# A change to a kernel

A Trainium2 kernel in Tile for eight cores. Each change is traced through the code before it is run; then its result is given, and at the end why.

## The inputs

From the reference program:

~~~python
kernel_name = 'mk_vit_tower_d1_tok_img1024_r4_26cbeb'
~~~

The reference program's inputs, by name, type and shape, before any split over the cores:

~~~text
x: bfloat16 [32, 3, 112, 112]
L0_tok_W: bfloat16 [256, 768]
L0_tok_b: bfloat16 [256]
L0_attn_w_attn: bfloat16 [256, 768]
L0_attn_w_proj: bfloat16 [256, 256]
L0_attn_lambda_q1: bfloat16 [8]
L0_attn_lambda_q2: bfloat16 [8]
L0_attn_lambda_k1: bfloat16 [8]
L0_attn_lambda_k2: bfloat16 [8]
L0_attn_gamma: bfloat16 [16]
L0_ffn_Wg: bfloat16 [16, 256]
L0_ffn_We_gate: bfloat16 [16, 128, 256]
L0_ffn_We_up: bfloat16 [16, 128, 256]
L0_ffn_We_down: bfloat16 [16, 256, 128]
L0_ffn_Ws_gate: bfloat16 [512, 256]
L0_ffn_Ws_up: bfloat16 [512, 256]
L0_ffn_Ws_down: bfloat16 [256, 512]
L0_ffn_Wsg: bfloat16 [1, 256]
~~~

## The kernel

This version passes the check below.

~~~python
import ml_dtypes
import numpy as np
import concourse.bass as bass
import concourse.tile as tile
from concourse import mybir
from concourse.kernels.custom_comms.mesh import tile_mesh_allgather_device
F32 = mybir.dt.float32
I32 = mybir.dt.int32
BF = mybir.dt.bfloat16
ACT = mybir.ActivationFunctionType
ALU = mybir.AluOpType
AX = mybir.AxisListType
PS = bass.MemoryType.PSUM
NEG = -1.0e30
LN_EPS = 1e-5
def input_shard_spec():
    return {"x": (("core_a", "core_b", "hbm"), None, None, None)}
def _tables():
    idn = np.eye(128, dtype=np.float32)
    hm = np.zeros((128, 4), np.float32)
    for p in range(128):
        hm[p, (p % 32) // 8] = 0.125
    i2 = np.zeros((128, 128), np.float32)
    mask_s = np.zeros((128, 49), np.float32)
    mask_t = np.zeros((128, 49), np.float32)
    negi = np.zeros((128, 98), np.float32)
    for h in (0, 64):
        for t in range(49):
            i2[h + t, t] = 1.0
            i2[h + t, 64 + t] = 1.0
            mask_s[h + t, t + 1:] = NEG
            mask_t[h + t, :t] = NEG
    for i in range(2):
        for t in range(49):
            negi[64 * i + t, 49 * i + t] = -1.0
    esel = np.zeros((128, 8, 49), np.float32)
    for r in range(4):
        for cj in range(8):
            esel[32 * r + cj, cj, :] = 1.0
    ta = np.concatenate([idn, hm], axis=1)
    tb = np.concatenate([i2, mask_s, mask_t, negi, esel.reshape(128, -1)], axis=1)
    return ta.astype(ml_dtypes.bfloat16), tb.astype(ml_dtypes.bfloat16)
RSEED = float(0x5F3759DF - (1 << 22))
def kernel(tc, ins, outs):
    nc = tc.nc
    out = outs[0]
    tab_a, tab_b = _tables()
    ta_d = nc.inline_tensor(tab_a, "tab_a")
    tb_d = nc.inline_tensor(tab_b, "tab_b")
    nosync = mybir.DependencyInfo(mybir.DependencyClass.NoSync, mybir.DependencyReason.DATA)
    with (
        tc.tile_pool(name="const", bufs=1) as cp,
        tc.tile_pool(name="wk", bufs=1) as wk,
        tc.tile_pool(name="rot", bufs=2) as rot,
        tc.tile_pool(name="hps", bufs=1, space=PS) as hps,
        tc.tile_pool(name="sps", bufs=2, space=PS) as sps,
        tc.tile_pool(name="bps", bufs=2, space=PS) as bps,
    ):
        def big(name, dt=F32):
            n = 512 if dt == F32 else 1024
            return bps.tile([128, 2, n], dt, name=name, tag="big")
        def sm(name):
            return sps.tile([128, 512], F32, name=name, tag="sm")
        xin = cp.tile([84, 1792], BF, name="xin")
        xsrc = ins["x"].rearrange("b c (g y) w -> (b c g) (y w)", g=7)
        nc.sync.dma_start(out=xin[:, 0:896], in_=xsrc[:, 0:896])
        nc.sync.dma_start(out=xin[:, 896:1792], in_=xsrc[:, 896:1792])
        ta = cp.tile([128, 132], BF, name="ta")
        nc.scalar.dma_start(out=ta[:], in_=ta_d[:, :])
        idb = ta[:, 0:128]
        wt = cp.tile([128, 6, 256], BF, name="wt")
        nc.sync.dma_start_transpose(out=wt[:], in_=ins["L0_tok_W"][:, :])
        brow = cp.tile([1, 256], BF, name="brow")
        nc.scalar.dma_start(out=brow[:], in_=ins["L0_tok_b"][:].rearrange("(o d) -> o d", o=1))
        wqkv = cp.tile([128, 2, 768], BF, name="wqkv")
        nc.scalar.dma_start(out=wqkv[:], in_=ins["L0_attn_w_attn"].rearrange("(k p) n -> p k n", p=128))
        lv = cp.tile([128, 4, 8], BF, name="lv")
        for i, k in enumerate(("lambda_q1", "lambda_q2", "lambda_k1", "lambda_k2")):
            nc.gpsimd.dma_start(out=lv[:, i, :], in_=ins["L0_attn_" + k][:].rearrange("(o d) -> o d", o=1).to_broadcast([128, 8]))
        tb = cp.tile([128, tab_b.shape[1]], BF, name="tb")
        nc.gpsimd.dma_start(out=tb[:], in_=tb_d[:, :])
        i2 = tb[:, 0:128]
        mask_s = tb[:, 128:177]
        mask_t = tb[:, 177:226]
        negi = tb[:, 226:324]
        esel = tb[:, 324:716].rearrange("p (c m) -> p c m", c=8)
        wproj = cp.tile([128, 2, 256], BF, name="wproj")
        wpv = ins["L0_attn_w_proj"].rearrange("(c r q) n -> c q r n", c=2, r=2)
        for c in range(2):
            nc.gpsimd.dma_start(out=wproj[64 * c:64 * c + 64], in_=wpv[c])
        gam = cp.tile([128, 1], BF, name="gam")
        with nc.allow_non_contiguous_dma(reason="16-value gamma and 256-value gate row"):
            nc.gpsimd.dma_start(out=gam[:, :], in_=ins["L0_attn_gamma"][:].rearrange("(o d u) -> o d u", o=1, u=1).to_broadcast([8, 16, 1]))
            wgt = cp.tile([128, 2, 32], BF, name="wgt")
            nc.gpsimd.dma_start(out=wgt[:, :, 16:17], in_=ins["L0_ffn_Wsg"].rearrange("o (k p) -> p k o", p=128))
        NE = 20
        wg = cp.tile([128, 2, NE * 128], BF, name="wg")
        wu = cp.tile([128, 2, NE * 128], BF, name="wu")
        wd = cp.tile([128, NE, 256], BF, name="wd")
        nc.sync.dma_start_transpose(out=wgt[:, :, 0:16], in_=ins["L0_ffn_Wg"][:, :])
        nc.sync.dma_start_transpose(out=wg[:, :, 2048:2560], in_=ins["L0_ffn_Ws_gate"][:, :])
        nc.sync.dma_start_transpose(out=wu[:, :, 2048:2560], in_=ins["L0_ffn_Ws_up"][:, :])
        nc.sync.dma_start_transpose(out=wd[:, 16:20, :], in_=ins["L0_ffn_Ws_down"][:, :])
        for q in range(4):
            e0 = 4 * q
            nc.sync.dma_start_transpose(out=wg[:, :, 512 * q:512 * q + 512], in_=ins["L0_ffn_We_gate"][e0:e0 + 4].rearrange("e h d -> (e h) d"))
            nc.sync.dma_start_transpose(out=wu[:, :, 512 * q:512 * q + 512], in_=ins["L0_ffn_We_up"][e0:e0 + 4].rearrange("e h d -> (e h) d"))
            nc.sync.dma_start_transpose(out=wd[:, e0:e0 + 4, :].rearrange("p e d -> p (e d)"), in_=ins["L0_ffn_We_down"][e0:e0 + 4].rearrange("e d h -> (e d) h"))
        nc.scalar.preload_act_table_set("natural_log_exp_and_others")
        warm = cp.tile([128, 512], BF, name="warm")
        nc.vector.memset(warm[:], 0.0)
        ones = cp.tile([1, 128], BF, name="ones")
        nc.vector.memset(ones[:], 1.0)
        epsb = cp.tile([128, 1], F32, name="epsb")
        nc.vector.memset(epsb[:, 0:1], LN_EPS)
        xh = wk.tile([128, 2, 4, 64], BF, name="xh")
        xl = wk.tile([128, 2, 4, 64], BF, name="xl")
        nc.gpsimd.memset(xh[:], 0.0)
        nc.gpsimd.memset(xl[:], 0.0)
        vaug = wk.tile([128, 2, 16, 32], F32, name="vaug")
        nc.gpsimd.memset(vaug[:], 0.0)
        nc.gpsimd.memset(vaug[:, :, :, 16:17], 1.0)
        msb = [wk.tile([128, 2, 32], BF, name=f"msb{u}") for u in range(4)]
        for m in msb:
            nc.gpsimd.memset(m[:], 0.0)
        sqs = [wk.tile([98, 8, 17], F32, name=f"sq{u}") for u in range(4)]
        for q_ in sqs:
            nc.gpsimd.memset(q_[:, :, 16:17], 8.0e-5)
        nwarm = [0]
        def warm_hb(n):
            for _ in range(n):
                nc.tensor.matmul(hb[1][:, 256:512], warm[:, 0:128], warm[:, 0:256], start=False, stop=True, skip_group_check=True)
        def keep_warm(n, dst=None):
            if dst is None:
                nwarm[0] += 1
                dst = big(f"wps{nwarm[0]}")[:, 0, :]
            for _ in range(n):
                nc.tensor.matmul(dst, warm[:, 0:128], warm[:, 0:dst.shape[-1]], start=True, stop=True, skip_group_check=True)
        with tc.manual_schedule(engines={mybir.EngineType.PE}):
            keep_warm(6)
            xps = [sps.tile([128, 1024], BF, name=f"xps{h}", tag="sm") for h in range(2)]
            xr = wk.tile([84, 7, 16, 16], BF, name="xr")
            xiv = xin[:].rearrange("p (y g w) -> p g y w", y=16, g=7)
            for h in range(2):
                xl_ = nc.vector.tensor_copy(xr[:, :, 8 * h:8 * h + 8, :], xiv[:, :, 8 * h:8 * h + 8, :])
            for h in range(2):
                for gx in range(7):
                    src = xr[:, gx, 8 * h:8 * h + 8, :].rearrange("p y w -> p (y w)")
                    nc.tensor.transpose(xps[h][:, 84 * gx:84 * gx + 84], src, idb[0:84, 0:84])
            keep_warm(2)
            pat = wk.tile([128, 2, 3, 4, 49], BF, name="pat")
            for p in range(2):
                for h in range(2):
                    for b in (2 * p, 2 * p + 1):
                        src = xps[h][:, 0:588].rearrange("p (x b c g) -> p b c g x", x=7, b=4, c=3)[:, b]
                        dst = pat[:, h, :, b].rearrange("p c (g x) -> p c g x", g=7)
                        if h == 0:
                            pc_ = nc.vector.tensor_copy(dst, src)
                        else:
                            nc.scalar.copy(dst, src)
            idf = cp.tile([128, 128], F32, name="idf")
            ic = nc.vector.tensor_copy(idf[:], idb)
            hmask = cp.tile([128, 4], F32, name="hmask")
            hc = nc.vector.tensor_copy(hmask[:], ta[:, 128:132])
            for x_ in (ic, hc):
                tc.add_manual_dep(x_.ins, pc_.ins.name, nosync, reason="after patches")
            hb = [hps.tile([128, 512], F32, name=f"hb{p}") for p in range(2)]
            for p in range(2):
                for h in range(2):
                    for c in range(3):
                        nc.tensor.matmul(hb[p][0:98, 0:256], pat[:, h, c, 2 * p:2 * p + 2, :].rearrange("q b t -> q (b t)"), wt[:, 2 * c + h, :],
                                         start=(h == 0 and c == 0), stop=False, skip_group_check=True)
                nc.tensor.matmul(hb[p][0:98, 0:256], ones[:, 0:98], brow[:], start=False, stop=True, skip_group_check=True)
            keep_warm(3)
        def rsqrt_col(v, scale, bias, nm):
            n = v.shape[0]
            hv = rot.tile([n, 1], F32, name=f"hv{nm}")
            nc.vector.tensor_scalar(hv[:], v, 0.5 * scale, 0.5 * bias, op0=ALU.mult, op1=ALU.add)
            y = rot.tile([n, 3], F32, name=f"ry{nm}")
            b = rot.tile([n, 2], F32, name=f"rb{nm}")
            nc.vector.tensor_scalar(y[:, 0:1].bitcast(I32), hv[:].bitcast(I32), -0.5, RSEED, op0=ALU.mult, op1=ALU.add)
            for i in range(2):
                yi = y[:, i:i + 1]
                nc.vector.tensor_scalar(b[:, i:i + 1], yi, yi, hv[:], op0=ALU.mult, op1=ALU.mult)
                nc.vector.scalar_tensor_tensor(y[:, i + 1:i + 2], b[:, i:i + 1], 1.5, yi, op0=ALU.subtract, op1=ALU.mult)
            return y[:, 2:3]
        exps = []
        lns = {}
        def ln_stats(nm, p, on_act):
            st = rot.tile([98, 6], F32, name=f"st{nm}{p}")
            nc.vector.bn_stats(st[:], hb[p][0:98, 0:256])
            mv = rot.tile([98, 2], F32, name=f"mv{nm}{p}")
            nc.vector.bn_aggr(mv[:], st[:])
            if on_act:
                lv_ = rot.tile([98, 2], F32, name=f"lv{nm}{p}")
                nc.scalar.activation(lv_[:, 0:1], mv[:, 1:2], ACT.Ln, bias=epsb[0:98, 0:1])
                exps.append(nc.scalar.activation(lv_[:, 1:2], lv_[:, 0:1], ACT.Exp, scale=-0.5))
                rs = lv_[:, 1:2]
            else:
                rs = rsqrt_col(mv[:, 1:2], 1.0, LN_EPS, f"{nm}{p}")
            lns[nm, p] = (mv, rs)
        def ln_apply(nm, p):
            mv, rs = lns[nm, p]
            xn = wk.tile([98, 256], F32, name=f"xn{nm}{p}")
            for k in range(2):
                nc.vector.tensor_scalar(xn[:, 128 * k:128 * k + 128], hb[p][0:98, 128 * k:128 * k + 128], mv[:, 0:1], rs, op0=ALU.subtract, op1=ALU.mult)
            return xn
        kt = [wk.tile([128, 2, 98], F32, name=f"kt{p}") for p in range(2)]
        qsb = [wk.tile([128, 2, 98], F32, name=f"qsb{p}") for p in range(2)]
        qbd = [wk.tile([128, 2, 4, 98], F32, name=f"qbd{p}") for p in range(2)]
        qks, vpss = [None] * 2, [None] * 2
        def ln_t(p, wu_):
            xn = ln_apply("a", p)
            xt = sm(f"xt{p}")
            keep_warm(wu_, xt[:])
            for k in range(2):
                nc.tensor.transpose(xt[:, 98 * k:98 * k + 98], xn[:, 128 * k:128 * k + 128], idf[0:98, 0:98])
            sv = xt[:, 0:196].rearrange("q (k i t) -> q k i t", k=2, i=2)
            hv = xh[:, :, 2 * p:2 * p + 2, 0:49]
            nc.scalar.copy(hv, sv)
            nc.vector.tensor_tensor(xl[:, :, 2 * p:2 * p + 2, 0:49], sv, hv, op=ALU.subtract)
        def qk_mm(p, lo, wu_=0):
            if not lo:
                qks[p] = sm(f"qk{p}")
                keep_warm(wu_, qks[p][:])
            qkv = qks[p][:, 0:392].rearrange("q (z c t) -> q z c t", z=2, c=2)
            src = xl if lo else xh
            for z in (0, 1):
                for c in range(2):
                    for k in range(2):
                        nc.tensor.matmul(qkv[:, z, c], wqkv[:, k, 256 * z + 128 * c:256 * z + 128 * c + 128],
                                         src[:, k, 2 * p:2 * p + 2, 0:49], start=(not lo and k == 0 and z == 0 and c == 0), stop=lo, skip_group_check=True)
            if lo:
                nc.scalar.copy(qsb[p][:], qkv[:, 0])
                nc.scalar.copy(kt[p][:], qkv[:, 1])
                for j in range(4):
                    if j != 2:
                        nc.vector.tensor_scalar(qbd[p][:, :, j, :], qsb[p][:], hmask[:, j:j + 1], None, op0=ALU.mult)
                    else:
                        nc.scalar.mul(qbd[p][:, :, j, :], qsb[p][:], hmask[:, j:j + 1])
        def v_mm(p, lo, wu_=0):
            if not lo:
                vpss[p] = sm(f"vps{p}")
                keep_warm(wu_, vpss[p][:])
            src = xl if lo else xh
            for k in range(2):
                nc.tensor.matmul(vpss[p][:, 0:256], src[:, k, 2 * p:2 * p + 2, :].rearrange("q i t -> q (i t)"),
                                 wqkv[:, k, 512:768], start=(not lo and k == 0), stop=lo, skip_group_check=True)
            if lo:
                nc.scalar.copy(vaug[:, p, :, 0:16], vpss[p][:, 0:256].rearrange("q (n d) -> q n d", d=16))
        nlam = cp.tile([128, 1], F32, name="nlam")
        gam4 = cp.tile([128, 1], F32, name="gam4")
        def consts(after):
            lp = cp.tile([128, 2, 8], F32, name="lp")
            a = nc.vector.tensor_tensor(lp[:], lv[:, 0:2, :], lv[:, 2:4, :], op=ALU.mult)
            g = nc.vector.tensor_scalar(gam4[:], gam[:], 3.2, None, op0=ALU.mult)
            for x in (a, g):
                tc.add_manual_dep(x.ins, after.ins.name, nosync, reason="late constants")
            ls = cp.tile([128, 2], F32, name="ls")
            nc.vector.tensor_reduce(ls[:], lp[:], axis=AX.X, op=ALU.add)
            le = cp.tile([128, 2], F32, name="le")
            exps.append(nc.scalar.activation(le[:], ls[:], ACT.Exp))
            nc.vector.tensor_scalar(nlam[:], le[:, 1:2], le[:, 0:1], 0.2, op0=ALU.subtract, op1=ALU.subtract)
        sts, pts, opss, o2s, maxs = {}, {}, {}, {}, {}
        def mask_mm(dst, mask):
            for rl in range(2):
                nc.tensor.matmul(dst[:, rl, 0:392], i2[64 * rl:64 * rl + 49, :],
                                 mask[64 * rl:64 * rl + 49, :].unsqueeze(1).to_broadcast([49, 8, 49]),
                                 start=True, stop=False, skip_group_check=True)
        def scores(us, ut):
            if us is not None:
                sb = big(f"sb{us}")
                mask_mm(sb, mask_s)
            if ut is not None:
                st = sts[ut] = big(f"st{ut}")
                mask_mm(st, mask_t)
            for c in range(2):
                if ut is not None:
                    p, rr = divmod(ut, 2)
                    for i in range(2):
                        for rl in range(2):
                            r = 2 * rr + rl
                            tok = slice(49 * i, 49 * i + 49)
                            nc.tensor.matmul(st[64 * i:64 * i + 49, rl, 196 * c:196 * c + 196],
                                             kt[p][32 * r:32 * r + 32, c, tok], qbd[p][32 * r:32 * r + 32, c, :, tok],
                                             start=False, stop=False, skip_group_check=True)
                if us is not None:
                    p, rr = divmod(us, 2)
                    for j in range(4):
                        for i in range(2):
                            for rl in range(2):
                                r = 2 * rr + rl
                                tok = slice(49 * i, 49 * i + 49)
                                cj = 4 * c + j
                                nc.tensor.matmul(sb[64 * i:64 * i + 49, rl, 49 * cj:49 * cj + 49],
                                                 qbd[p][32 * r:32 * r + 32, c, j, tok], kt[p][32 * r:32 * r + 32, c, tok],
                                                 start=False, stop=True, skip_group_check=True)
            if us is not None:
                maxs[us] = nc.vector.tensor_reduce(msb[us][:, :, 0:8], sb[:, :, 0:392].rearrange("p r (h s) -> p r h s", h=8),
                                                   axis=AX.X, op=ALU.max)
        mtss = {}
        def neg_max(u):
            rr = u % 2
            st = sts[u]
            for rl in range(2):
                r = 2 * rr + rl
                nc.tensor.matmul(st[32 * r:32 * r + 32, 0, 392:490], msb[u][:, rl, :], negi, start=False, stop=True, skip_group_check=True)
            mts = mtss[u] = rot.tile([128, 98], BF, name=f"mts{u}", tag="mts")
            nc.scalar.copy(mts[64 * rr:64 * rr + 64, :], st[64 * rr:64 * rr + 64, 0, 392:490])
        def softmax_t(u):
            rr = u % 2
            st, mts = sts[u], mtss[u]
            for cj in range(8):
                for i in range(2):
                    for rl in range(2):
                        r = 2 * rr + rl
                        nc.tensor.matmul(st[64 * i:64 * i + 49, rl, 49 * cj:49 * cj + 49],
                                         esel[32 * r:32 * r + 32, cj, :], mts[32 * r:32 * r + 32, 49 * i:49 * i + 49],
                                         start=False, stop=True, skip_group_check=True)
            pt = wk.tile([128, 2, 8, 49], F32, name=f"pt{u}")
            exps.append(nc.scalar.activation(pt[:].rearrange("p r h t -> p r (h t)"), st[:, :, 0:392], ACT.Exp))
            pts[u] = pt
        ots = {}
        def pv(u, warmups=0):
            p, rr = divmod(u, 2)
            pt = pts[u]
            if u >= 2:
                ob = big(f"ops{u}")
                ops = [ob[:, i, :] for i in range(2)]
            else:
                ops = [sm(f"ops{u}{i}")[:] for i in range(2)]
            keep_warm(warmups, ops[0])
            for rl in range(2):
                r = 2 * rr + rl
                for c in range(2):
                    for jj in range(2):
                        for i in range(2):
                            qd = 2 * c + jj
                            nc.tensor.matmul(ops[i][32 * qd:32 * qd + 32, 98 * rl:98 * rl + 98],
                                             vaug[64 * i:64 * i + 49, p, 8 * c + 2 * r + jj, :],
                                             pt[64 * i:64 * i + 49, rl, 4 * c + 2 * jj:4 * c + 2 * jj + 2, :],
                                             start=True, stop=True)
            ot = ots[u] = wk.tile([128, 4, 2, 49], F32, name=f"ot{u}")
            for i in range(2):
                otc = nc.scalar.copy(ot[:, :, i, :], ops[i][:, 0:196].rearrange("q (m t) -> q m t", m=4))
            if u == 3:
                exps.append(otc)
        pst = {}
        def post_a(u):
            ot = ots[u]
            tps = sm(f"tps{u}")
            tq = tps[0:98, :].rearrange("t (a c r q) -> t a r c q", a=2, c=2, r=2)
            for rl in range(2):
                for a in range(2):
                    nc.tensor.transpose(tq[:, a, rl], ot[:, 2 * rl + a].rearrange("q i t -> q (i t)"), idf[:])
            tv = tps[0:98, :].rearrange("t (a n d) -> t a n d", a=2, n=8, d=32)
            rc = rot.tile([98, 2, 8], F32, name=f"rc{u}")
            nc.vector.reciprocal(rc[:], tv[:, :, :, 16])
            aa = rot.tile([98, 2, 8, 16], F32, name=f"aa{u}")
            nc.vector.tensor_tensor(aa[:], tv[:, :, :, 0:16], rc[:].unsqueeze(3).to_broadcast([98, 2, 8, 16]), op=ALU.mult)
            oo = rot.tile([98, 8, 16], F32, name=f"oo{u}")
            nc.vector.scalar_tensor_tensor(oo[:], aa[:, 1], nlam[0:98], aa[:, 0], op0=ALU.mult, op1=ALU.add)
            sq = sqs[u]
            nc.vector.scalar_tensor_tensor(sq[:, :, 0:16], oo[:], 0.5, oo[:], op0=ALU.mult, op1=ALU.mult)
            hv = rot.tile([98, 8], F32, name=f"rh{u}")
            nc.vector.tensor_reduce(hv[:], sq[:], axis=AX.X, op=ALU.add)
            pst[u] = (oo, hv)
        def post_b(u, on_act):
            oo, hv = pst[u]
            y = rot.tile([98, 3, 8], F32, name=f"yy{u}")
            if on_act:
                nc.scalar.activation(y[:, 0], hv[:], ACT.Ln, scale=2.0)
                exps.append(nc.scalar.activation(y[:, 2], y[:, 0], ACT.Exp, scale=-0.5))
            else:
                g = rot.tile([98, 2, 8], F32, name=f"yg{u}")
                b = rot.tile([98, 2, 8], F32, name=f"yb{u}")
                nc.vector.tensor_scalar(y[:, 0].bitcast(I32), hv[:].bitcast(I32), -0.5, RSEED, op0=ALU.mult, op1=ALU.add)
                nc.vector.tensor_tensor(g[:, 0], hv[:], y[:, 0], op=ALU.mult)
                nc.vector.tensor_tensor(b[:, 0], g[:, 0], y[:, 0], op=ALU.mult)
                nc.vector.scalar_tensor_tensor(y[:, 1], b[:, 0], 1.5, y[:, 0], op0=ALU.subtract, op1=ALU.mult)
                nc.vector.scalar_tensor_tensor(g[:, 1], b[:, 0], 1.5, g[:, 0], op0=ALU.subtract, op1=ALU.mult)
                nc.vector.tensor_tensor(b[:, 1], g[:, 1], y[:, 1], op=ALU.mult)
                nc.vector.scalar_tensor_tensor(y[:, 2], b[:, 1], 1.5, y[:, 1], op0=ALU.subtract, op1=ALU.mult)
            o2 = o2s[u] = rot.tile([98, 8, 16], F32, name=f"o2{u}")
            nc.vector.tensor_tensor(o2[:], oo[:], y[:, 2].unsqueeze(2).to_broadcast([98, 8, 16]), op=ALU.mult)
        xos = {}
        def proj_t(u):
            op_ = sm(f"op{u}")
            nc.tensor.transpose(op_[:, 0:98], o2s[u][:].rearrange("t n d -> t (n d)"), idf[0:98, 0:98])
            xoh = rot.tile([128, 98], BF, name=f"xoh{u}")
            xol = rot.tile([128, 98], BF, name=f"xol{u}")
            nc.scalar.mul(xoh[:], op_[:, 0:98], gam4[:])
            nc.vector.scalar_tensor_tensor(xol[:], op_[:, 0:98], gam4[:], xoh[:], op0=ALU.mult, op1=ALU.subtract)
            xos[u] = (xoh, xol)
        def proj(u):
            p, rr = divmod(u, 2)
            for src in xos[u]:
                nc.tensor.matmul(hb[p][0:98, 0:256], src[:], wproj[:, rr, :], start=False, stop=True, skip_group_check=True)
        xb = [wk.tile([128, 2, 98], BF, name=f"xb{p}") for p in range(2)]
        xbl = [wk.tile([128, 2, 98], BF, name=f"xbl{p}") for p in range(2)]
        wr = [wk.tile([98, 17], BF, name=f"wr{p}") for p in range(2)]
        silus = []
        x2s, lgs = {}, {}
        xms = {}
        def ln2_n(p, on_act):
            ln_stats("b", p, on_act)
            xms[p] = ln_apply("b", p)
        def ln2_t(p):
            xm = xms[p]
            x2 = sm(f"x2{p}")
            for k in range(2):
                nc.tensor.transpose(x2[:, 98 * k:98 * k + 98], xm[:, 128 * k:128 * k + 128], idf[0:98, 0:98])
            sv = x2[:, 0:196].rearrange("q (k t) -> q k t", k=2)
            if p == 0:
                nc.vector.tensor_copy(xb[p][:], sv)
            else:
                nc.scalar.copy(xb[p][:], sv)
            nc.vector.tensor_tensor(xbl[p][:], sv, xb[p][:], op=ALU.subtract)
        def router(p):
            lg = sm(f"lg{p}")
            n = 0
            for src in (xb[p], xbl[p]):
                for k in range(2):
                    nc.tensor.matmul(lg[0:98, 0:17], src[:, k, :], wgt[:, k, 0:17], start=(n == 0), stop=(n == 3))
                    n += 1
            ll = rot.tile([98, 16], F32, name=f"ll{p}")
            nc.vector.tensor_copy(ll[:], lg[0:98, 0:16])
            t8 = rot.tile([98, 8], F32, name=f"t8{p}")
            nc.vector.max(t8[:], ll[:])
            th = rot.tile([98, 2], F32, name=f"th{p}")
            nc.vector.tensor_tensor(th[:, 0:1], t8[:, 0:1], t8[:, 1:2], op=ALU.subtract)
            nc.vector.tensor_copy(th[:, 1:2], lg[0:98, 16:17])
            tt = rot.tile([98, 2], F32, name=f"tt{p}")
            silus.append(nc.scalar.activation(tt[:], th[:], ACT.Tanh, scale=0.5))
            w2 = rot.tile([98, 1], F32, name=f"w2{p}")
            nc.vector.tensor_scalar(w2[:], tt[:, 0:1], -0.5, 0.5, op0=ALU.mult, op1=ALU.add)
            nc.vector.tensor_scalar(wr[p][:, 16:17], tt[:, 1:2], 0.5, 0.5, op0=ALU.mult, op1=ALU.add)
            nc.vector.memset(t8[:, 2:8], 3.0e38)
            ml = rot.tile([98, 16], F32, name=f"ml{p}")
            nc.vector.match_replace(out=ml[:], in_to_replace=t8[:], in_values=ll[:], imm_value=-3.0e38)
            sel = rot.tile([98, 16], F32, name=f"sel{p}")
            nc.vector.tensor_tensor(sel[:], ml[:], ll[:], op=ALU.not_equal)
            eq = rot.tile([98, 16], F32, name=f"eq{p}")
            nc.vector.tensor_scalar(eq[:], ll[:], t8[:, 0:1], tt[:, 0:1], op0=ALU.is_equal, op1=ALU.mult)
            nc.vector.scalar_tensor_tensor(wr[p][:, 0:16], eq[:], w2[:], sel[:], op0=ALU.add, op1=ALU.mult)
        every = wk.tile([98, 2, 8, 256], BF, name="every")
        hus = {}
        def moe_up(p, g):
            gu = big(f"gu{p}{g}")
            for z, w in ((0, wg), (1, wu)):
                for e in range(4):
                    m = 4 * g + e
                    for k in range(2):
                        nc.tensor.matmul(gu[:, z, 98 * e:98 * e + 98], w[:, k, 128 * m:128 * m + 128], xb[p][:, k, :],
                                         start=(k == 0), stop=(k == 1), skip_group_check=True)
            sg = rot.tile([128, 392], BF, name=f"sg{p}{g}", tag="sg")
            silus.append(nc.scalar.activation(sg[:], gu[:, 0, 0:392], ACT.Silu))
            if p == 0:
                us = rot.tile([128, 392], BF, name=f"us{p}{g}", tag="us")
                nc.scalar.copy(us[:], gu[:, 1, 0:392])
                hu = hus[p, g] = wk.tile([128, 392], BF, name=f"hu{p}{g}")
                nc.vector.tensor_tensor(hu[:], sg[:], us[:], op=ALU.mult)
            else:
                hu = hus[p, g] = wk.tile([128, 392], F32, name=f"hu{p}{g}")
                nc.vector.tensor_tensor(hu[:], sg[:], gu[:, 1, 0:392], op=ALU.mult)
        hhs = {}
        def moe_w(p, g):
            wbp = sm(f"wb{p}{g}")
            for e in range(1 if g == 4 else 4):
                m = 4 * g + e
                nc.tensor.matmul(wbp[:, 98 * e:98 * e + 98], wr[p][:, m:m + 1].to_broadcast([98, 128]),
                                 idb[0:98, 0:98], start=True, stop=True, skip_group_check=True)
            hh = hhs[p, g] = rot.tile([128, 4, 98], BF, name=f"hh{p}{g}", tag="hh")
            huv = hus[p, g][:].rearrange("p (e t) -> p e t", e=4)
            ne = 1 if g == 4 else 4
            wsrc = wbp[:, 0:98 * ne].rearrange("p (e t) -> p e t", e=ne)
            if p == 0:
                ws = rot.tile([128, ne, 98], BF, name=f"ws{p}{g}", tag=f"ws{ne}")
                nc.scalar.copy(ws[:], wsrc)
                wsrc = ws[:]
            if g == 4:
                wsrc = wsrc.to_broadcast([128, 4, 98])
            (nc.gpsimd if p == 0 else nc.vector).tensor_tensor(hh[:], huv, wsrc, op=ALU.mult)
        def moe_down(p, g):
            for e in range(4):
                nc.tensor.matmul(hb[p][0:98, 0:256], hhs[p, g][:, e, :], wd[:, 4 * g + e, :],
                                 start=False, stop=True, skip_group_check=True)
        def gather(p):
            mine = wk.tile([98, 256], BF, name=f"mine{p}")
            nc.scalar.copy(mine[:], hb[p][0:98, 0:256])
            ev = every[:, p]
            tile_mesh_allgather_device(tc, ev, mine[:], "R p f -> S p R f", replica_groups=[list(range(8))])
            ov = out.rearrange("(r p i) t d -> p (i t) r d", r=8, p=2)[p]
            nc.sync.dma_start(out=ov, in_=ev)
        with tc.manual_schedule(engines={mybir.EngineType.PE, mybir.EngineType.Activation}):
            ln_stats("a", 0, True)
            ln_stats("a", 1, True)
            ln_t(0, 0)
            qk_mm(0, False, 2)
            qk_mm(0, True)
            ln_t(1, 2)
            v_mm(0, False, 1)
            scores(0, None)
            qk_mm(1, False)
            qk_mm(1, True)
            v_mm(0, True)
            v_mm(1, False, 1)
            v_mm(1, True)
            consts(maxs[0])
            scores(1, 0)
            neg_max(0)
            warm_hb(3)
            softmax_t(0)
            warm_hb(6)
            scores(2, 1)
            neg_max(1)
            pv(0)
            softmax_t(1)
            warm_hb(4)
            post_a(0)
            scores(3, 2)
            neg_max(2)
            pv(1)
            softmax_t(2)
            warm_hb(4)
            post_b(0, True)
            proj_t(0)
            post_a(1)
            warm_hb(2)
            scores(None, 3)
            neg_max(3)
            warm_hb(2)
            pv(2)
            softmax_t(3)
            proj(0)
            warm_hb(2)
            post_b(1, True)
            post_a(2)
            proj_t(1)
            pv(3)
            warm_hb(4)
            proj(1)
            post_b(2, True)
            ln2_n(0, True)
            warm_hb(2)
            post_a(3)
            warm_hb(8)
            proj_t(2)
            warm_hb(2)
            ln2_t(0)
            with tc.high_priority(offset=2000):
                post_b(3, False)
            warm_hb(3)
            proj(2)
            warm_hb(2)
        with tc.manual_schedule(engines={mybir.EngineType.PE}):
            router(0)
            moe_up(0, 4)
            with tc.high_priority(offset=2000):
                proj_t(3)
            moe_up(0, 0)
            with tc.high_priority(offset=2000):
                proj(3)
                ln2_n(1, False)
            moe_up(0, 1)
            moe_up(0, 2)
            moe_w(0, 4)
            moe_w(0, 0)
            with tc.high_priority(offset=2000):
                ln2_t(1)
            moe_up(0, 3)
            moe_down(0, 4)
            router(1)
            moe_w(0, 1)
            moe_down(0, 0)
            moe_up(1, 4)
            moe_w(0, 2)
            moe_down(0, 1)
            moe_up(1, 0)
            moe_w(0, 3)
            moe_down(0, 2)
            moe_up(1, 1)
            moe_down(0, 3)
            gather(0)
            moe_w(1, 4)
            moe_up(1, 2)
            moe_w(1, 0)
            moe_down(1, 4)
            moe_up(1, 3)
            moe_w(1, 1)
            moe_down(1, 0)
            moe_w(1, 2)
            moe_down(1, 1)
            moe_w(1, 3)
            moe_down(1, 2)
            moe_down(1, 3)
            gather(1)
        pre = nc.scalar.preload_act_table_set("silu_and_others")
        for x in exps:
            tc.add_manual_dep(pre.ins, x.ins.name, nosync, reason="table order")
        for x in silus:
            tc.add_manual_dep(x.ins, pre.ins.name, nosync, reason="table order")
~~~

## The check

Each version is built for the chip and then run in the instruction-level simulator with its race detector on. The run must end, and the outputs must be finite and agree with the reference within bounds. A version can fail by a data race, a semaphore race, a deadlock, NaN or inf, wrong values, a read of memory that it has not written, or a refusal by the build. The simulator fills memory that was never written with NaN and refuses most reads of bytes that still belong to an earlier tile. Tile gives a tile its slot at its first write; tiles of one tag take their slots in the order in which the code first writes them, while other ready work may be reordered; a deadlock over slots is found when the kernel is built. The race detector takes semaphore waits and drains, with what follows from them, as order. Queue order serves between TensorE's matmuls and transposes, except in the row-tile case below; on another engine it does not order a compute instruction's write after an earlier compute instruction's read, whatever the distance. It also counts as data races, when nothing orders them, two engines on one PSUM bank and 32-partition quadrant, reads included; two matmuls from different row tiles of one tiling mode into one bank and quadrant; and two Pool instructions in which different Q7 cores both read or both write the same 16 partitions, the cores being counted from each operand's start partition. A wait on an engine's compute instruction covers its earlier compute instructions. Most reads of SBUF or PSUM bytes last written under another tensor's name are refused, padding included.

## Change 1, to the kernel above

~~~diff
--- before.py
+++ after.py
@@ -22,23 +22,23 @@
         hm[p, (p % 32) // 8] = 0.125
     i2 = np.zeros((128, 128), np.float32)
     mask_s = np.zeros((128, 49), np.float32)
-    mask_t = np.zeros((128, 49), np.float32)
     negi = np.zeros((128, 98), np.float32)
+    mcols = np.zeros((128, 56), np.float32)
+    esel = np.zeros((128, 8, 64), np.float32)
     for h in (0, 64):
         for t in range(49):
             i2[h + t, t] = 1.0
             i2[h + t, 64 + t] = 1.0
             mask_s[h + t, t + 1:] = NEG
-            mask_t[h + t, :t] = NEG
+            mcols[h + t, t + 1:49] = -NEG
+            esel[h + 8 + t, :, t] = 1.0
+        for cj in range(8):
+            esel[h + cj, cj, 0:49] = 1.0
     for i in range(2):
         for t in range(49):
             negi[64 * i + t, 49 * i + t] = -1.0
-    esel = np.zeros((128, 8, 49), np.float32)
-    for r in range(4):
-        for cj in range(8):
-            esel[32 * r + cj, cj, :] = 1.0
     ta = np.concatenate([idn, hm], axis=1)
-    tb = np.concatenate([i2, mask_s, mask_t, negi, esel.reshape(128, -1)], axis=1)
+    tb = np.concatenate([i2, mask_s, negi, mcols, esel.reshape(128, -1)], axis=1)
     return ta.astype(ml_dtypes.bfloat16), tb.astype(ml_dtypes.bfloat16)
 RSEED = float(0x5F3759DF - (1 << 22))
 def kernel(tc, ins, outs):
@@ -81,9 +81,9 @@
         nc.gpsimd.dma_start(out=tb[:], in_=tb_d[:, :])
         i2 = tb[:, 0:128]
         mask_s = tb[:, 128:177]
-        mask_t = tb[:, 177:226]
-        negi = tb[:, 226:324]
-        esel = tb[:, 324:716].rearrange("p (c m) -> p c m", c=8)
+        negi = tb[:, 177:275]
+        mcols = tb[:, 275:331]
+        esel = tb[:, 331:843].rearrange("p (c m) -> p c m", c=8)
         wproj = cp.tile([128, 2, 256], BF, name="wproj")
         wpv = ins["L0_attn_w_proj"].rearrange("(c r q) n -> c q r n", c=2, r=2)
         for c in range(2):
@@ -120,9 +120,10 @@
         vaug = wk.tile([128, 2, 16, 32], F32, name="vaug")
         nc.gpsimd.memset(vaug[:], 0.0)
         nc.gpsimd.memset(vaug[:, :, :, 16:17], 1.0)
-        msb = [wk.tile([128, 2, 32], BF, name=f"msb{u}") for u in range(4)]
+        msb = [wk.tile([128, 2, 64], BF, name=f"msb{u}") for u in range(4)]
         for m in msb:
-            nc.gpsimd.memset(m[:], 0.0)
+            for rl in range(2):
+                nc.gpsimd.tensor_copy(m[:, rl, 8:64], mcols)
         sqs = [wk.tile([98, 8, 17], F32, name=f"sq{u}") for u in range(4)]
         for q_ in sqs:
             nc.gpsimd.memset(q_[:, :, 16:17], 8.0e-5)
@@ -262,20 +263,21 @@
             exps.append(nc.scalar.activation(le[:], ls[:], ACT.Exp))
             nc.vector.tensor_scalar(nlam[:], le[:, 1:2], le[:, 0:1], 0.2, op0=ALU.subtract, op1=ALU.subtract)
         sts, pts, opss, o2s, maxs = {}, {}, {}, {}, {}
-        def mask_mm(dst, mask):
+        sbs = {}
+        def s_mask(u):
+            sb = sbs[u] = big(f"sb{u}")
             for rl in range(2):
-                nc.tensor.matmul(dst[:, rl, 0:392], i2[64 * rl:64 * rl + 49, :],
-                                 mask[64 * rl:64 * rl + 49, :].unsqueeze(1).to_broadcast([49, 8, 49]),
+                nc.tensor.matmul(sb[:, rl, 0:392], i2[64 * rl:64 * rl + 49, :],
+                                 mask_s[64 * rl:64 * rl + 49, :].unsqueeze(1).to_broadcast([49, 8, 49]),
                                  start=True, stop=False, skip_group_check=True)
+        def t_init(u):
+            st = sts[u] = big(f"st{u}")
+            for rl in range(2):
+                nc.tensor.matmul(st[:, rl, 0:1], warm[:, 0:128], warm[:, 0:1], start=True, stop=False, skip_group_check=True)
         def scores(us, ut):
-            if us is not None:
-                sb = big(f"sb{us}")
-                mask_mm(sb, mask_s)
-            if ut is not None:
-                st = sts[ut] = big(f"st{ut}")
-                mask_mm(st, mask_t)
             for c in range(2):
                 if ut is not None:
+                    st = sts[ut]
                     p, rr = divmod(ut, 2)
                     for i in range(2):
                         for rl in range(2):
@@ -285,6 +287,7 @@
                                              kt[p][32 * r:32 * r + 32, c, tok], qbd[p][32 * r:32 * r + 32, c, :, tok],
                                              start=False, stop=False, skip_group_check=True)
                 if us is not None:
+                    sb = sbs[us]
                     p, rr = divmod(us, 2)
                     for j in range(4):
                         for i in range(2):
@@ -300,22 +303,18 @@
                                                    axis=AX.X, op=ALU.max)
         mtss = {}
         def neg_max(u):
-            rr = u % 2
-            st = sts[u]
+            mp = sm(f"mp{u}")
             for rl in range(2):
-                r = 2 * rr + rl
-                nc.tensor.matmul(st[32 * r:32 * r + 32, 0, 392:490], msb[u][:, rl, :], negi, start=False, stop=True, skip_group_check=True)
+                nc.tensor.matmul(mp[64 * rl:64 * rl + 64, 0:98], msb[u][:, rl, :], negi, start=True, stop=True, skip_group_check=True)
             mts = mtss[u] = rot.tile([128, 98], BF, name=f"mts{u}", tag="mts")
-            nc.scalar.copy(mts[64 * rr:64 * rr + 64, :], st[64 * rr:64 * rr + 64, 0, 392:490])
+            nc.scalar.copy(mts[:], mp[:, 0:98])
         def softmax_t(u):
-            rr = u % 2
             st, mts = sts[u], mtss[u]
             for cj in range(8):
                 for i in range(2):
                     for rl in range(2):
-                        r = 2 * rr + rl
-                        nc.tensor.matmul(st[64 * i:64 * i + 49, rl, 49 * cj:49 * cj + 49],
-                                         esel[32 * r:32 * r + 32, cj, :], mts[32 * r:32 * r + 32, 49 * i:49 * i + 49],
+                        nc.tensor.matmul(st[64 * i:64 * i + 64, rl, 49 * cj:49 * cj + 49],
+                                         esel[64 * rl:64 * rl + 64, cj, :], mts[64 * rl:64 * rl + 64, 49 * i:49 * i + 49],
                                          start=False, stop=True, skip_group_check=True)
             pt = wk.tile([128, 2, 8, 49], F32, name=f"pt{u}")
             exps.append(nc.scalar.activation(pt[:].rearrange("p r h t -> p r (h t)"), st[:, :, 0:392], ACT.Exp))
@@ -342,9 +341,7 @@
                                              start=True, stop=True)
             ot = ots[u] = wk.tile([128, 4, 2, 49], F32, name=f"ot{u}")
             for i in range(2):
-                otc = nc.scalar.copy(ot[:, :, i, :], ops[i][:, 0:196].rearrange("q (m t) -> q m t", m=4))
-            if u == 3:
-                exps.append(otc)
+                nc.scalar.copy(ot[:, :, i, :], ops[i][:, 0:196].rearrange("q (m t) -> q m t", m=4))
         pst = {}
         def post_a(u):
             ot = ots[u]
@@ -407,7 +404,8 @@
             xms[p] = ln_apply("b", p)
         def ln2_t(p):
             xm = xms[p]
-            x2 = sm(f"x2{p}")
+            xl2 = x2s[p] = big(f"x2{p}")
+            x2 = xl2[:, 0, :]
             for k in range(2):
                 nc.tensor.transpose(x2[:, 98 * k:98 * k + 98], xm[:, 128 * k:128 * k + 128], idf[0:98, 0:98])
             sv = x2[:, 0:196].rearrange("q (k t) -> q k t", k=2)
@@ -417,7 +415,7 @@
                 nc.scalar.copy(xb[p][:], sv)
             nc.vector.tensor_tensor(xbl[p][:], sv, xb[p][:], op=ALU.subtract)
         def router(p):
-            lg = sm(f"lg{p}")
+            lg = x2s[p][:, 1, :]
             n = 0
             for src in (xb[p], xbl[p]):
                 for k in range(2):
@@ -492,7 +490,8 @@
             tile_mesh_allgather_device(tc, ev, mine[:], "R p f -> S p R f", replica_groups=[list(range(8))])
             ov = out.rearrange("(r p i) t d -> p (i t) r d", r=8, p=2)[p]
             nc.sync.dma_start(out=ov, in_=ev)
-        with tc.manual_schedule(engines={mybir.EngineType.PE, mybir.EngineType.Activation}):
+        HP = lambda: tc.high_priority(offset=2000)
+        with tc.manual_schedule(engines={mybir.EngineType.PE}):
             ln_stats("a", 0, True)
             ln_stats("a", 1, True)
             ln_t(0, 0)
@@ -500,78 +499,74 @@
             qk_mm(0, True)
             ln_t(1, 2)
             v_mm(0, False, 1)
+            s_mask(0)
+            t_init(0)
             scores(0, None)
+            scores(None, 0)
+            neg_max(0)
             qk_mm(1, False)
             qk_mm(1, True)
+            softmax_t(0)
             v_mm(0, True)
-            v_mm(1, False, 1)
+            v_mm(1, False)
             v_mm(1, True)
             consts(maxs[0])
-            scores(1, 0)
-            neg_max(0)
-            warm_hb(3)
-            softmax_t(0)
-            warm_hb(6)
+            s_mask(1)
+            scores(1, None)
+            pv(0)
+            t_init(1)
+            neg_max(1)
+            s_mask(2)
             scores(2, 1)
-            neg_max(1)
-            pv(0)
             softmax_t(1)
-            warm_hb(4)
             post_a(0)
+            s_mask(3)
+            pv(1)
+            t_init(2)
+            neg_max(2)
             scores(3, 2)
-            neg_max(2)
-            pv(1)
             softmax_t(2)
-            warm_hb(4)
             post_b(0, True)
+            post_a(1)
             proj_t(0)
-            post_a(1)
-            warm_hb(2)
+            t_init(3)
+            pv(2)
+            neg_max(3)
             scores(None, 3)
-            neg_max(3)
-            warm_hb(2)
-            pv(2)
+            post_b(1, True)
             softmax_t(3)
+            post_a(2)
             proj(0)
-            warm_hb(2)
-            post_b(1, True)
-            post_a(2)
             proj_t(1)
             pv(3)
-            warm_hb(4)
             proj(1)
             post_b(2, True)
             ln2_n(0, True)
-            warm_hb(2)
-            post_a(3)
-            warm_hb(8)
+            with HP():
+                post_a(3)
+            ln2_t(0)
             proj_t(2)
-            warm_hb(2)
-            ln2_t(0)
-            with tc.high_priority(offset=2000):
-                post_b(3, False)
-            warm_hb(3)
+            with HP():
+                post_b(3, True)
+            router(0)
             proj(2)
-            warm_hb(2)
-        with tc.manual_schedule(engines={mybir.EngineType.PE}):
-            router(0)
             moe_up(0, 4)
-            with tc.high_priority(offset=2000):
+            with HP():
                 proj_t(3)
             moe_up(0, 0)
-            with tc.high_priority(offset=2000):
+            with HP():
                 proj(3)
                 ln2_n(1, False)
             moe_up(0, 1)
-            moe_up(0, 2)
             moe_w(0, 4)
             moe_w(0, 0)
-            with tc.high_priority(offset=2000):
+            moe_up(0, 2)
+            moe_down(0, 4)
+            with HP():
                 ln2_t(1)
+            moe_w(0, 1)
             moe_up(0, 3)
-            moe_down(0, 4)
             router(1)
-            moe_w(0, 1)
             moe_down(0, 0)
             moe_up(1, 4)
             moe_w(0, 2)
~~~

### Trace

1. Hunks in order.
 - `_tables`: `mask_t` goes, `mcols` [128,56] enters, `esel` becomes [128,8,64] with rows `h + cj` and `h + 8 + t`. `tb` is re-sliced.
 - `msb` widens to [128,2,64]. The Pool memset becomes two copies of `mcols` into columns 8:64.
 - `mask_mm` splits into `s_mask` (full mask into `sb`) and `t_init` (one column of each bank of `st`). `scores` takes tiles already allocated.
 - `neg_max` writes a new "sm" tile `mp`, and `mts` is copied on 128 partitions. `softmax_t` uses K=64, M=64 into `st[64i:64i+64]`.
 - `exps.append(otc)` is removed.
 - `x2` and `lg` move from "sm" into the two banks of one "big" tile.
 - ACT leaves the manual schedule, the order of stages changes, `warm_hb` calls go, and `post_b(3, True)` uses ACT.

2. Table offsets: 128+49 = 177, +98 = 275, +56 = 331, +512 = 843. The slices match the concatenation. Odd bf16 offsets are whole elements, so the start addresses are legal. Closed.

3. Is `msb` fully written before `neg_max` reads it? Pool writes `m[:, rl, 8:64]` for rl=0,1, and the reduce writes `msb[us][:, :, 0:8]` on 128 partitions. Together that is 64 columns. The reduce reads `sb` rows 49..63, which `s_mask` wrote as zeros, since `i2` has M=128. Both Pool operands start at partition 0, so each Q7 core keeps its own 16 partitions. Closed.

4. Does `mp` hold the right numbers? `mp[64rl+m, 49i+t]` is minus `msb[64i+t, rl, m]`. For m=0..7 it is the negated maximum. For m=8+s it is −1e30 when s>t, else 0. The two matmuls carry `start=True`, but they write quadrants 0-1 and 2-3, so neither clears the other's bits. Together they fill 128 rows, so `nc.scalar.copy(mts[:], mp[:, 0:98])` reads written bytes. Closed.

5. Does `softmax_t` add the right mask? For m<49, `esel` picks row `64rl+cj` (minus max) and row `64rl+8+m` (−1e30 for m>t). The old `mask_t[h+t, :t] = NEG` masked the same cells (source index greater than target). K rows 57..63 of each half are zero on both operands. Values on the used rows are right. Closed.

6. Row tiles: bank `rl` gets scores from row 32r with r=2rr+rl, one row tile per bank for a given u. `softmax_t` feeds bank `rl` only from rows 64rl. `t_init` uses K=128, another mode. Within one tile, no two row tiles of one mode share a bank and quadrant. Closed.

7. Slots of "sm", PE in code order: xt0, qk0, xt1, vps0, mp0, qk1, vps1, ops00, ops01, mp1, tps0, ops10, ops11, mp2, tps1, op0, mp3, and on. `vps0` stays live across mp0 and qk1. mp0 takes xt1's slot after its two readers, and qk1 takes mp0's after the ACT copy. `v_mm(0, True)` then lets vps0 be freed, and vps1 can take qk1's slot after its two ACT copies. `pv(1)` needs two slots, those of mp1 and tps0, whose readers need nothing later on PE. Closed.

8. Slots of "big", after wps1..wps3: sb0, st0, sb1, st1, sb2, sb3, st2, st3, ops2, ops3, x20, gu04, gu00, gu01, gu02, x21, gu03, gu14, and on. Middle trip: sb3 waits for the reduce of sb2 or the exp of st1, both fed by earlier PE work. x21 stays until `router(1)`, while gu03 uses the other slot, freed by gu02's Silu and copy. No cycle appears.

9. Can the table order cycle now that ACT is free? `pre` follows every entry of `exps`. The last is `post_b(3, True)`, which needs `post_a(3)`, whose transposes precede `router(0)` on PE. No exp needs a Silu or Tanh. The dropped `otc` edge is only a Copy, which the Trainium skill's ScalarE page names as filler present in every table set. Closed.

10. `lg = x2s[p][:, 1, :]`: bank 1 opens with `start=(n == 0)`, and `x2` sits in bank 0, so the clear cannot touch the transposes. `ll` and `th` read rows 0:98, all written. Closed.

11. Which rows of `st` are written before the exp over `st[:, :, 0:392]` on 128 partitions? Formerly `mask_mm` wrote all 128 rows and 392 columns with `start=True`. Now `t_init` writes only column 0:
 `nc.tensor.matmul(st[:, rl, 0:1], warm[:, 0:128], warm[:, 0:1], start=True, ...)`.
 It clears the bank's bits, sets the bit of column 0, and leaves columns 1..391 holding whatever the slot held.

12. `scores` then writes `st[64 * i:64 * i + 49, rl, 196 * c:196 * c + 196]` with `start=False`. Bits are clear there, so rows 0..48 and 64..112 are overwritten. Rows 49..63 and 113..127 are not named. The Trainium skill's PSUM page states that a matmul write sets the bit for all 32 partitions of each quadrant it touches, with inactive partitions' data untouched. So in quadrants 1 and 3 columns 0..391 now have the bit set over old bytes.

13. `softmax_t` writes `st[64 * i:64 * i + 64, rl, 49cj..]`, M=64, `start=False`. Does this define rows 49..63? `esel` columns 49..63 are zero there, except that no row has t≥49, so the product is 0. With the bit set, the chip adds that 0 to the old contents; it does not overwrite. Only with a bit per element would this be an overwrite.

14. What are the old bytes for u=0? Earlier "big" tiles are wps1..wps3, which write only `[:, 0, :]`. `sb0` takes one slot and `st0` the other. In `st0` bank 0 holds a `wps` tile's zeros, bytes of another tensor. Bank 1 was never written, so it is NaN in rows 49..63, columns 1..391. Adding 0 leaves NaN. For later u the slot holds rows of `sb` or `st`, bytes under another name.

15. Does anything use these rows? `pv` reads `pt[64 * i:64 * i + 49]`, so outputs would not change. The accumulation and then `nc.scalar.activation(pt[:]..., st[:, :, 0:392], ACT.Exp)` still touch them. The check refuses most reads of bytes never written or last written under another name. The doubt is whether the simulator keeps the bit per quadrant, as measured, or per element; the kernel text does not decide it.

16. Weighing: masks, slots, table order and row tiles hold. The one fault found is the pad rows of `st`, first met in u=0, where `softmax_t` accumulates onto bytes that `t_init` did not write and the exp reads them. With quadrant-wide bits that is certain on every schedule. With element-wise bits the M=64 writes define the rows and the version passes. The forecast leans to a refused read, with much doubt.

Verdict before the run: it reads memory that it has not written, or goes out of bounds (chance of passing: 47 in 100).

### Result

The version read memory that it had not written, or went out of bounds.

~~~text
concourse.bass_interp.WorkerFailure: Worker process crashed during simulation: 1 (exit code 1), 2 (exit code 1), 3 (exit code 1), 4 (exit code 1), 5 (exit code 1), 6 (exit code 1), 7 (exit code 1), 8 (exit code 1)
Worker 1 raised RuntimeError: Attempt to read data for psum tensor st0_336 (id: 13) accessed memory that's potentially conflicting with
- wps3_250 (line 61, id: 7)
(The other workers' errors are in this exception's `raised`, and on stderr.)
~~~

## Trying a fix

Steps 11 to 14 found it. `st0_336` takes the slot of `wps3_250`, the third rotating "big" tile from `keep_warm`, whose bank 0 bytes survive in the pad rows. `t_init` must define all 392 columns, which covers every `st` and both its later accumulation and exp.

~~~diff
--- before.py
+++ after.py
@@ -274,5 +274,5 @@
             st = sts[u] = big(f"st{u}")
             for rl in range(2):
-                nc.tensor.matmul(st[:, rl, 0:1], warm[:, 0:128], warm[:, 0:1], start=True, stop=False, skip_group_check=True)
+                nc.tensor.matmul(st[:, rl, 0:392], warm[:, 0:128], warm[:, 0:392], start=True, stop=False, skip_group_check=True)
         def scores(us, ut):
             for c in range(2):
~~~

Each `st` bank now receives zeros on 128 rows and 392 columns before `scores`, so score and mask products add to defined values and the pad rows give exp(0). `warm` has 512 zero columns, and no tile, slot or instruction is added. Slots already passed the build. The remaining risk is a race or a value error after the first softmax, hidden by the crash, with ACT left free; the static checks of row tiles and masks make that less likely. Chance of passing: 83 in 100.

The patched version passed the check.

The run confirms that the full opening removes the refused read and that no other fault fails the check; the patched version was not run on a chip. The patch cures the fault: every pad row that `softmax_t` adds to is now defined. It gives up the one-column opening and keeps the rest of the change, the mask inside `softmax_t` included. The 49-row score writes in `scores` are another place to mend, but `kt` has only 98 token columns, too few for a 64-row write at `i` = 1.

## Why change 1 failed

By the Trainium skill's PSUM page, which decides the case, the bit belongs to a 32-partition quadrant and a column. The 49-row score writes therefore set it for the pad rows too, and the later 64-row write adds there instead of overwriting.

In the first kernel `mask_mm` covered 128 rows and 392 columns with `start=True`. In change 1 `t_init` covers only column 0, so in the other columns the pad rows still hold the bytes of the slot's earlier tile.

On a chip (not run) the outputs would be unharmed, by the code: the stale rows stay in their own partitions and `pv` reads only `pt[64 * i:64 * i + 49]`.

The trace in hindsight. The forecast was right; steps 11 to 14 decided it. One detail of step 12 is false: it calls the bits clear in all the columns that the scores write, but `t_init` had set column 0's. There the scores add to its zeros, and the pad rows hold those zeros, not old bytes. The verdict rests on columns 1..391, as step 14 says. The table offsets (177, 275, 331, 843), the 57 used K rows and both slot orders recount correctly. Step 15 left open whether the bits are per quadrant or per element; the refusal fits the quadrant rule, since the 64-row writes would otherwise have defined those rows. That step also said rightly that the outputs do not depend on them. The message does not report the NaN in bank 1 (step 14): it names `wps3_250`, which was written only in bank 0. The trace named no second fault, and the patched version showed none.

To carry over. When a full-bank opening matmul is replaced by a smaller one, compare the rows and columns of every later `start=False` write, and of every later read, with those really written. A matmul write of 49 rows sets the bits of its columns on all 64 rows of the two quadrants that it touches, so a later 64-row `start=False` write to those columns, with no `start=True` between, adds to whatever the other 15 rows hold.
